# A change to a kernel

A Trainium2 kernel in raw Bass. Each change is traced through the code before it is run; then its result is given, and at the end why.

## The kernel

This version passes the check below. Parts that the changes do not touch are left out, as marked.

~~~python
from contextlib import ExitStack
import concourse.bass as bass
from concourse import mybir
F32 = mybir.dt.float32
F32R = mybir.dt.float32r
BF16 = mybir.dt.bfloat16
I32 = mybir.dt.int32
ALU = mybir.AluOpType
ACT = mybir.ActivationFunctionType
AX_X = mybir.AxisListType.X
P = 128
EPS = 1e-5
NEG = -1e30
JITTER2 = 0.02
def head_order(H):
    return [[8 * (g // 2) + g % 2 + 2 * i for i in range(4)] for g in range(H // 4)]
def spread(ap, axis, count):
    wide = ap.unsqueeze(axis)
    shape = list(wide.shape)
    shape[axis] = count
    return wide.broadcast_to(shape)
def build_decoder(nc, x, xT, ctxT, mask, wqT, wkT, wvT, woT, cwqT, cwkT, cwvT, cwoT, cbq, cbk, cbv, cbo,
                  parts, routerT, gateT, upT, down, out):
    B, S, D = x.shape
    H, DQ = 16, 64
    HC, DC = 16, 8
    E = routerT.shape[1]
    F = gateT.shape[1] // E
    NG = H // 4
    FB = F // P
    KB = E * FB
    CH = 256
    NCH = B * S // CH
    TB = CH // P
    WP = E * F // B
    GROUPS = head_order(H)
    ORDER = [("s", 0), ("s", 1), ("s", 2), ("c", 0), ("s", 3), ("c", 1), ("c", 2), ("c", 3)]
    AT_X2, AT_LOGITS, AT_CAT, AT_OUT = 1, 2, (3, 6), 7
    WIDE = 10
    assert (S, D, H * DQ, HC * DC) == (P, P, 1024, D)
    with ExitStack() as ctx:
        def sb(name, shape, dt=F32):
            return ctx.enter_context(nc.sbuf_tensor(name, shape, dt))
        def sem(name):
            return ctx.enter_context(nc.semaphore(name))
        x_tok = sb("x_tok", [P, B, D])
        xT_all = sb("xT_all", [P, (B + 2) * S])
        ctxT_all = sb("ctxT_all", [P, (B + 2) * S])
        mask_add = sb("mask_add", [P, B, S], BF16)
        raw = sb("raw", [P, 2 * E * F])
        w_raw = raw[:, 0:3 * H * DQ].rearrange("p (a c) -> p a c", a=3)
        gu_raw = raw[:].rearrange("p (a c) -> p a c", a=2)
        w_hi = sb("w_hi", [P, 3, H * DQ], F32R)
        w_lo = sb("w_lo", [P, 3, H * DQ], F32R)
        wo_sb = sb("wo_sb", [P, H * DQ // P, D])
        cwv_sb = sb("cwv_sb", [P, D])
        cwo_sb = sb("cwo_sb", [P, D])
# ... lines 58 to 120 left out
        dense_w = sb("dense_w", [P, B, E])
        w_cur = sb("w_cur", [P, TB, E])
        NS = 3
        NH = 4
        silu = probs_s[:].rearrange("p a h t -> p (a h t)")[:, 0:NS * CH].rearrange("p (a t) -> p a t", a=NS)
        hid = masked_s[:].rearrange("p a h t -> p (a h t)").rearrange("p (a t) -> p a t", a=NH)
        free_s = probsT_s[:].rearrange("p a h t -> p (a h t)")
        acc = free_s[:, 0:TB * D].rearrange("p (a d) -> p a d", a=TB)
        y_out = free_s[:, TB * D:2 * TB * D].rearrange("p (a d) -> p a d", a=TB)
        keep1, keep2, hot1, hot2, s2 = [
            free_s[:, 2 * TB * D + i * B * E:2 * TB * D + (i + 1) * B * E].rearrange("p (b e) -> p b e", b=B)
            for i in range(5)]
        stat3 = sb("stat3", [P, TB, 6])
        mv3 = sb("mv3", [P, TB, 4])
        bank = [ctx.enter_context(nc.psum_tensor(f"bank{i}", [P, 512], F32)) for i in range(8)]
        SA, SB_, SC, TA, TB_, TC, OS, OC = bank
        SCORES = (SA, SB_, SC)
        TURNED = (TA, TB_, TC)
        def k_banks(first):
            return (OC, SC) if first else (SC, TC)
        PLACE = {group: i for i, group in enumerate(ORDER)}
        GU_BANK = bank[0:4]
        Y_BANK = [bank[4], bank[6]]
        ld_xT, ld_wq, ld_wk, ld_wv, ld_x, ld_ctx, ld_mask, ld_wo, ld_cw, ld_gu, ld_down = [
            sem(f"ld_{n}") for n in "xT wq wk wv x ctx mask wo cw gu down".split()]
        cw_ready = sem("cw_ready")
        stored = sem("stored")
        consts = sem("consts")
        mask_set = sem("mask_set")
        ones_set = sem("ones_set")
        w_hi_done = sem("w_hi_done")
        w_lo_done = sem("w_lo_done")
        gu_split = sem("gu_split")
        (x_split, qk_proj, qk_evac, v_proj, v_evac, rec_s, cat_norm, catT_ps, catT_evac, wo_s, res1_done, stat1_done,
         aggr1_done, var1_done, pow1_done, x1_ready) = [sem(n) for n in (
             "x_split qk_proj qk_evac v_proj v_evac rec_s cat_norm catT_ps catT_evac wo_s res1_done stat1_done "
             "aggr1_done var1_done pow1_done x1_ready").split()]
        scored = {k: sem(f"scored_{k}") for k in "sc"}
        maxed = {k: sem(f"maxed_{k}") for k in "sc"}
        exped = {k: sem(f"exped_{k}") for k in "sc"}
        turned = {k: sem(f"turned_{k}") for k in "sc"}
        turned_evac = {k: sem(f"turned_evac_{k}") for k in "sc"}
        mixed = {k: sem(f"mixed_{k}") for k in "sc"}
        (ctx_ready, ctx_copied, mask_ready, ck_proj, cv_proj, ck_evac, cv_evac, x1T_ps, x1T_evac, cq_proj, cq_evac, k_hi_done,
         q_hi_done, x1bo_done, stack_k, stack_q, rec_c, ccat_norm) = [sem(n) for n in (
             "ctx_ready ctx_copied mask_ready ck_proj cv_proj ck_evac cv_evac x1T_ps x1T_evac cq_proj cq_evac k_hi_done "
             "q_hi_done x1bo_done stack_k stack_q rec_c ccat_norm").split()]
        (ccatT_ps, ccatT_evac, wo_c, res2_done, stat2_done, aggr2_done, var2_done, pow2_done, x2_ready, x2T_ps,
         x2T_evac, logit_ps, logit_evac, x2_split) = [sem(n) for n in (
             "ccatT_ps ccatT_evac wo_c res2_done stat2_done aggr2_done var2_done pow2_done x2_ready x2T_ps "
             "x2T_evac logit_ps logit_evac x2_split").split()]
        (r_step, r_exp_in, r_exp, dense_ready, w_cur_set, acc_set, gated, silued, hid_done, down_ps, combined, chained,
         stat3_done, aggr3_done, var3_done, pow3_done, y_ready) = [sem(n) for n in (
             "r_step r_exp_in r_exp dense_ready w_cur_set acc_set gated silued hid_done down_ps combined chained "
             "stat3_done aggr3_done var3_done pow3_done y_ready").split()]
        def wait(eng, s, value):
            if not isinstance(value, int) or value > 0:
                eng.wait_ge(s, value)
        def wait_apart(eng, *waits):
            waits = [(s, v if isinstance(v, int) else eng.snap(eng.to_reg(v), min_val=0)) for s, v in waits]
            eng.wait_ge(consts, 2)
            for s, v in waits:
                wait(eng, s, v)
        def slots(eng, slot):
            slot(0, 0, True, False, False)
            slot(1, 1, True, True, False)
            with eng.Fori(1, B // 2) as pair:
                slot(pair * 2, 0, True, True, True)
                slot(pair * 2 + 1, 1, True, True, True)
            slot(B, 0, False, True, True)
            slot(B + 1, 1, False, False, True)
        block = ctx.enter_context(nc.Block())
        @block.sync
        def _(sp):
            sp.dma_start(xT_all[:, 0:B * S], xT).then_inc(ld_xT, 16)
            sp.dma_start(w_raw[:, 0, :], wqT).then_inc(ld_wq, 16)
            sp.dma_start(w_raw[:, 2, :], wvT).then_inc(ld_wv, 16)
            sp.dma_start(wo_sb[:], woT).then_inc(ld_wo, 16)
            sp.dma_start(cwqk_raw[:, 0], cwqT).then_inc(ld_cw, 16)
            sp.dma_start(cwqk_raw[:, 1], cwkT).then_inc(ld_cw, 16)
            sp.dma_start(cwv_sb[:], cwvT).then_inc(ld_cw, 16)
            sp.dma_start(cwo_sb[:], cwoT).then_inc(ld_cw, 16)
            sp.dma_start(cb[:, 0], cbq).then_inc(ld_cw, 16)
            sp.dma_start(cb[:, 1], cbk).then_inc(ld_cw, 16)
            sp.dma_start(part[:], parts).then_inc(ld_cw, 16)
            sp.dma_start(cbrow[:, 0, :], cbv.rearrange("(a d) -> a d", a=1).broadcast_to([P, D])).then_inc(ld_cw, 16)
            sp.dma_start(cbrow[:, 1, :], cbo.rearrange("(a d) -> a d", a=1).broadcast_to([P, D])).then_inc(ld_cw, 16)
            sp.dma_start(router_sb[:], routerT).then_inc(ld_cw, 16)
            sp.wait_ge(w_lo_done, 3)
            sp.dma_start(gu_raw[:, 0, :], gateT).then_inc(ld_gu, 16)
            sp.dma_start(gu_raw[:, 1, :], upT).then_inc(ld_gu, 16)
            sp.dma_start(down_sb[:], down).then_inc(ld_down, 16)
            for c in range(NCH):
                for tb in range(TB):
                    b = c * TB + tb
                    sp.wait_ge(y_ready, b + 1)
                    sp.dma_start(out[b], y_out[:, tb, :]).then_inc(stored, 16)
            sp.wait_ge(stored, 16 * B)
        @block.gpsimd
        def _(pool):
            def split_x(n):
                wait_apart(pool, (v_proj, 2 * n), (ld_xT, 16))
                src = xT_all[:, bass.ds(n * S, 2 * S)]
                pool.tensor_copy(x_hi[:], src).then_inc(x_split, 1)
                wait_apart(pool, (x_split, n + 1))
                pool.tensor_tensor(x_lo[:], src, x_hi[:].bitcast(F32), ALU.subtract).then_inc(x_split, 1)
            def split_ctx(n):
                wait_apart(pool, (ck_proj, n), (ld_ctx, 16))
                src = ctxT_all[:, bass.ds(n * S, 2 * S)]
                pool.tensor_copy(ctx_hi[:], src).then_inc(ctx_ready, 1)
                wait_apart(pool, (ctx_ready, n + 1))
                pool.tensor_tensor(ctx_lo[:], src, ctx_hi[:].bitcast(F32), ALU.subtract).then_inc(ctx_ready, 1)
            pool.memset(xT_all[:, B * S:], 0.0)
            pool.memset(ctxT_all[:, B * S:], 0.0)
            pool.memset(ident[:], 0.0)
            pool.memset(causal[:], 0.0)
            pool.memset(minus_half[:], -0.5)
            for e in range(E):
                last = pool.memset(pos[:, :, e:e + 1], float(e - E))
            last.then_inc(consts, 1)
            pool.wait_ge(consts, 1)
            pool.affine_select(out=ident[:], in_=ident[:], compare_op=ALU.not_equal, fill=1.0,
                               base=0, pattern=[[-1, P]], channel_multiplier=1)
            pool.affine_select(out=causal[:], in_=causal[:], compare_op=ALU.is_ge, fill=NEG,
                               base=0, pattern=[[-1, P]], channel_multiplier=1).then_inc(consts, 1)
            split_x(0)
            pool.wait_ge(ld_cw, 160)
            pool.tensor_scalar(cwq_sb[:], cwqk_raw[:, 0], DC ** -0.5, None, ALU.mult)
            pool.tensor_scalar(cbq_sb[:], cb[:, 0], DC ** -0.5, None, ALU.mult)
            pool.tensor_copy(cwk_hi[:], cwqk_raw[:, 1]).then_inc(cw_ready, 1)
            pool.wait_ge(cw_ready, 1)
            pool.tensor_tensor(cwk_lo[:], cwqk_raw[:, 1], cwk_hi[:].bitcast(F32), ALU.subtract).then_inc(cw_ready, 1)
            split_ctx(0)
            pool.wait_ge(ld_mask, 16)
            pool.tensor_scalar(mask_add[:], mask_all, 0.0, NEG, ALU.is_equal, ALU.mult).then_inc(mask_set, 1)
            def slot(n, odd, do_self, do_cross, do_post):
                m, l = n - 1, n - 2
                if do_cross:
                    pool.wait_ge(x1_ready, m + 1)
                    wait(pool, res2_done, m)
                    pool.tensor_tensor(x1bo[:], x1[:], cbrow[:, 1, :], ALU.add).then_inc(x1bo_done, 1)
                if do_post:
                    pool.wait_ge(var2_done, l + 1)
                    pool.tensor_tensor(mv2[:, 3:4], mv2[:, 2:3], minus_half[:, 0:1], ALU.pow).then_inc(pow2_done, 1)
                if do_self:
                    pool.wait_ge(ld_gu, 32)
                    raw = gu_raw[:, :, bass.ds(n * WP, WP)]
                    hi, lo = gu_hi[:, :, bass.ds(n * WP, WP)], gu_lo[:, :, bass.ds(n * WP, WP)]
                    pool.tensor_copy(hi, raw).then_inc(gu_split, 1)
                    wait_apart(pool, (gu_split, 2 * n + 1))
                    pool.tensor_tensor(lo, raw, hi.bitcast(F32), ALU.subtract).then_inc(gu_split, 1)
                    if odd:
                        split_x(n + 1)
                        split_ctx(n + 1)
                    else:
                        wait_apart(pool, (cv_proj, n))
                        pool.tensor_copy(ctx_cur[:], ctxT_all[:, bass.ds(n * S, 2 * S)]).then_inc(ctx_copied, 2)
                if do_post:
                    wait_apart(pool, (x2_ready, l + 1))
                    pool.tensor_copy(x2_all[:, bass.ds(l, 1), :].rearrange("p a d -> p (a d)"), x2_cur[:])
                    wait_apart(pool, (x2T_evac, l + 1))
                    hi, lo = x2T_hi[:, bass.ds(l * S, S)], x2T_lo[:, bass.ds(l * S, S)]
                    pool.tensor_copy(hi, x2T_cur[:]).then_inc(x2_split, 1)
                    wait_apart(pool, (x2_split, 2 * l + 1))
                    pool.tensor_tensor(lo, x2T_cur[:], hi.bitcast(F32), ALU.subtract).then_inc(x2_split, 1)
                if do_self:
                    wait_apart(pool, (maxed["c"], NG * n), (mask_set, 1))
                    pool.tensor_copy(mask_cur[:], mask_add[:, bass.ds(n, 1), :].rearrange("p a d -> p (a d)"))\
                        .then_inc(mask_ready, 1)
                    pool.wait_ge(var1_done, n + 1)
                    pool.tensor_tensor(mv1[:, 3:4], mv1[:, 2:3], minus_half[:, 0:1], ALU.pow).then_inc(pow1_done, 1)
            slots(pool, slot)
            for c in range(NCH):
                for tb in range(TB):
                    pool.wait_ge(var3_done, c * TB + tb + 1)
                    pool.tensor_tensor(mv3[:, tb, 3:4], mv3[:, tb, 2:3], minus_half[:, 0:1],
                                       ALU.pow).then_inc(pow3_done, 1)
        @block.scalar
        def _(act):
            act.dma_start(w_raw[:, 1, :], wkT).then_inc(ld_wk, 16)
            act.dma_start(ctxT_all[:, 0:B * S], ctxT).then_inc(ld_ctx, 16)
            act.dma_start(mask_all, mask.rearrange("b q t -> q b t")).then_inc(ld_mask, 16)
            act.dma_start(x_tok[:], x.rearrange("b q d -> q b d")).then_inc(ld_x, 16)
            for i, (ld, scale) in enumerate(((ld_wq, DQ ** -0.5), (ld_wk, 1.0), (ld_wv, 1.0))):
                act.wait_ge(ld, 16)
                act.activation(w_hi[:, i, :], w_raw[:, i, :], ACT.Copy, scale=scale).then_inc(w_hi_done, 1)
            def exp(kind, g, n):
                masked, probs, nmax = (masked_s, probs_s, nmax_s) if kind == "s" else (masked_c, probs_c, nmax_c)
                act.wait_ge(maxed[kind], NG * n + g + 1)
                wait(act, turned[kind], NG * n + g - 1)
                for i in range(4):
                    last = act.activation(probs[:, g % 2, i, :], masked[:, g % 2, i, :], ACT.Exp, scale=-1.0,
                                          bias=nmax[:, 4 * g + i:4 * g + i + 1])
                last.then_inc(exped[kind], 1)
            def slot(n, odd, do_self, do_cross, do_post):
                m, l = n - 1, n - 2
                def evac_qk(p):
                    act.wait_ge(qk_proj, 4 * n + p + 1)
                    act.copy(qkT[:, :, p, :], (SA, SB_)[p % 2][:].rearrange("p (a c) -> p a c", a=2)).then_inc(qk_evac, 1)
                def evac_x1T():
                    act.wait_ge(x1T_ps, m + 1)
                    act.copy(x1T[:], TB_[:, 0:S]).then_inc(x1T_evac, 1)
                def round_q():
                    if do_cross:
                        act.wait_ge(cq_evac, m + 1)
                        wait(act, stack_q, m)
                        act.activation(q_hi[:], q_f[:], ACT.Copy, scale=part[:, 0:1]).then_inc(q_hi_done, 1)
                def evac_v(c, b):
                    act.wait_ge(v_proj, 2 * n + c + 1)
                    act.copy(v_sb[:, 8 * c:8 * c + 8, 0:DQ], b[:].rearrange("p (h v) -> p h v", v=DQ)).then_inc(v_evac, 1)
                order = [(k, g, n if k == "s" else m) for k, g in ORDER]
                live = {"s": do_self, "c": do_cross}
                def at(i):
                    if live[order[i][0]]:
                        exp(*order[i])
                first = isinstance(n, int) and n == 0
                def evac_k(a):
                    wait(act, stack_k, n)
                    if first:
                        act.wait_ge(cw_ready, 2)
                    act.wait_ge(ck_proj, n + a + 1)
                    for c in range(2):
                        s = 2 * a + c
                        last = act.activation(k_f[:, s, :], k_banks(first)[a][:, c * 2 * S:(c + 1) * 2 * S], ACT.Identity,
                                              bias=cb[:, 1, s:s + 1])
                    last.then_inc(ck_evac, 1)
                def round_k():
                    act.wait_ge(ck_evac, n + 2)
                    act.activation(k_hi[:], k_f[:], ACT.Copy, scale=part[:, 1:2]).then_inc(k_hi_done, 2)
                if do_self and not odd:
                    evac_qk(0)
                    evac_qk(1)
                    if not first:
                        evac_k(0)
                    evac_qk(2)
                    if not first:
                        evac_k(1)
                        round_k()
                    evac_qk(3)
                    if do_cross:
                        evac_x1T()
                    for p in range(4, 7):
                        evac_qk(p)
                    round_q()
                    evac_qk(7)
                    at(0)
                elif do_cross:
                    at(0)
                    evac_x1T()
                    if not odd:
                        round_q()
                elif odd:
                    at(0)
                if do_self:
                    wait(act, mixed["s"], NG * n)
                    if first:
                        act.wait_ge(ones_set, 1)
                    evac_v(0, OS)
                    at(1)
                    if odd:
                        round_q()
                    evac_v(1, TC)
                    if first:
                        evac_k(0)
                        evac_k(1)
                        round_k()
                for i in range(len(order) + 1):
                    if 2 <= i < len(order):
                        at(i)
                    if i and order[i - 1][0] == "c" and do_cross:
                        g = order[i - 1][1]
                        act.wait_ge(turned["c"], NG * m + g + 1)
                        wait(act, mixed["c"], NG * m + g - 1)
                        act.copy(probsT_c[:, g % 2].rearrange("p h t -> p (h t)"),
                                 TURNED[(i - 1) % 3][:]).then_inc(turned_evac["c"], 1)
                    if i == AT_X2 + 1 and do_post:
                        act.wait_ge(x2T_ps, l + 1)
                        act.copy(x2T_cur[:], OC[:, 0:S]).then_inc(x2T_evac, 1)
            slots(act, slot)
            act.wait_ge(r_exp_in, 1)
            act.activation(r_a[:, 4:6].rearrange("p a b e -> p (a b e)"),
                           r_a[:, 0:2].rearrange("p a b e -> p (a b e)"), ACT.Exp).then_inc(r_exp, 1)
            for c in range(NCH):
                for k in range(KB):
                    i = c * KB + k
                    act.wait_ge(gated, i + 1)
                    wait(act, hid_done, i - NS + 1)
                    act.activation(silu[:, i % NS, :], GU_BANK[i % 4][:, 0:CH], ACT.Silu).then_inc(silued, 1)
        @block.vector
        def _(dve):
            dve.memset(v_sb[:], 1.0)
            dve.memset(cv[:], 1.0).then_inc(ones_set, 1)
            dve.wait_ge(ones_set, 1)
            for i, scale in enumerate((DQ ** -0.5, 1.0, 1.0)):
                dve.wait_ge(w_hi_done, i + 1)
                dve.scalar_tensor_tensor(out=w_lo[:, i, :], in0=w_raw[:, i, :], scalar=scale,
                                         in1=w_hi[:, i, :].bitcast(F32), op0=ALU.mult,
                                         op1=ALU.subtract).then_inc(w_lo_done, 1)
            def group_max(kind, g, n):
                masked, nmax, add = (masked_s, nmax_s, causal) if kind == "s" else (masked_c, nmax_c, mask_cur)
                waits = [(scored[kind], NG * n + g + 1), (exped[kind], NG * n + g - 1)]
                if kind == "c" and g == 0:
                    waits.append((mask_ready, n + 1))
                wait_apart(dve, *waits)
                for i in range(4):
                    last = dve.tensor_tensor_reduce(
                        out=masked[:, g % 2, i, :], in0=SCORES[PLACE[kind, g] % 3][:, i * S:(i + 1) * S], in1=add[:], scale=-1.0,
                        scalar=3e38, op0=ALU.add, op1=ALU.min, accum_out=nmax[:, 4 * g + i:4 * g + i + 1])
                last.then_inc(maxed[kind], 1)
            def evac_turned(kind, g, n):
                if kind == "c":
                    return
                dve.wait_ge(turned["s"], NG * n + g + 1)
                wait(dve, mixed["s"], NG * n + g - 1)
                dve.tensor_copy(probsT_s[:, g % 2].rearrange("p h t -> p (h t)"), TURNED[PLACE[kind, g] % 3][:])\
                    .then_inc(turned_evac["s"], 1)
            def normalise_s(g, n):
                o = OS[:, 0:4 * (DQ + 1)].rearrange("p (h v) -> p h v", h=4)
                dve.wait_ge(mixed["s"], NG * n + g + 1)
                r = rsum_s[:, 4 * g:4 * g + 4]
                dve.reciprocal(r, o[:, :, DQ]).then_inc(rec_s, 1)
                dve.wait_ge(rec_s, NG * n + g + 1)
                dve.tensor_tensor(cat[:, g], o[:, :, 0:DQ], spread(r, 2, DQ),
                                  ALU.mult).then_inc(cat_norm, 1)
            def evac_catT(a, n):
                dve.wait_ge(catT_ps, 2 * n + a + 1)
                dve.tensor_copy(catT[:, 4 * a:4 * a + 4, :].rearrange("p c t -> p (c t)"), TC[:]).then_inc(catT_evac, 1)
            def statistics(res, stat, mv, sems, n):
                res_done, stat_done, aggr_done, var_done = sems
                dve.wait_ge(res_done, n + 1)
                dve.bn_stats(stat, res).then_inc(stat_done, 1)
                wait_apart(dve, (stat_done, n + 1))
                dve.bn_aggr(mv[:, 0:2], stat).then_inc(aggr_done, 1)
                dve.wait_ge(aggr_done, n + 1)
                dve.tensor_scalar(mv[:, 2:3], mv[:, 1:2], EPS, None, ALU.add).then_inc(var_done, 1)
            def slot(n, odd, do_self, do_cross, do_post):
                m, l = n - 1, n - 2
                order = [(k, g, n if k == "s" else m) for k, g in ORDER]
                live = {"s": do_self, "c": do_cross}
                def at(i, f):
                    if 0 <= i < len(order) and live[order[i][0]]:
                        f(*order[i])
                def stack_of_q():
                    dve.wait_ge(q_hi_done, m + 1)
                    wait(dve, scored["c"], NG * m)
                    dve.scalar_tensor_tensor(out=q_stack[:], in0=q_f[:], scalar=part[:, 2:3], in1=q_hi[:].bitcast(F32),
                                             op0=ALU.mult, op1=ALU.add).then_inc(stack_q, 1)
                if odd:
                    at(0, group_max)
# ... lines 470 to 474 left out
                if do_post:
                    dve.wait_ge(wo_c, l + 1)
                    dve.wait_ge(x1bo_done, l + 1)
                    dve.tensor_tensor(res2[:], OC[:, 0:D], x1bo[:], ALU.add).then_inc(res2_done, 1)
                    statistics(res2[:], stat2[:], mv2, (res2_done, stat2_done, aggr2_done, var2_done), l)
                if do_cross:
# ... lines 481 to 483 left out
                    dve.tensor_tensor(q_f[:], SC[:].rearrange("p (s t) -> p s t", s=4), spread(cbq_sb[:], 2, S),
                                      ALU.add).then_inc(cq_evac, 1)
                if do_cross and odd:
                    dve.wait_ge(cv_proj, m + 2)
                    dve.wait_ge(ld_cw, 160)
                    wait(dve, mixed["c"], NG * m)
                    for a in range(2):
                        last = dve.tensor_tensor(cv[:, a * HC:(a + 1) * HC, 0:DC],
# ... lines 492 to 499 left out
                for i in range(len(order) + 1):
                    at(i, evac_turned)
                    at(i + 2, group_max)
                    if i == AT_X2 - 1 and do_post:
                        dve.wait_ge(pow2_done, l + 1)
                        dve.tensor_scalar(x2_cur[:], res2[:], mv2[:, 0:1], mv2[:, 3:4], ALU.subtract,
                                          ALU.mult).then_inc(x2_ready, 1)
                    if i >= 1 and order[i - 1][0] == "s" and do_self:
                        normalise_s(order[i - 1][1], n)
# ... lines 509 to 514 left out
                if do_self and not odd:
                    dve.wait_ge(k_hi_done, n + 2)
                    wait(dve, scored["c"], NG * n)
                    dve.scalar_tensor_tensor(out=k_stack[:], in0=k_f[:], scalar=part[:, 3:4], in1=k_hi[:].bitcast(F32),
                                             op0=ALU.mult, op1=ALU.add).then_inc(stack_k, 2)
                if do_self:
                    dve.wait_ge(wo_s, n + 1)
                    dve.wait_ge(ld_x, 16)
                    dve.tensor_tensor(res1[:], OS[:, 0:D], x_tok[:, bass.ds(n, 1), :].rearrange("p a d -> p (a d)"),
                                      ALU.add).then_inc(res1_done, 1)
                    statistics(res1[:], stat1[:], mv1, (res1_done, stat1_done, aggr1_done, var1_done), n)
                if do_cross:
# ... lines 527 to 530 left out
                    dve.tensor_tensor(ccat[:], o[:, :, 0:DC], spread(rsum_c[:], 2, DC),
                                      ALU.mult).then_inc(ccat_norm, 1)
                if do_self:
                    dve.wait_ge(pow1_done, n + 1)
                    wait(dve, x1T_ps, n)
                    wait(dve, x1bo_done, n)
                    dve.tensor_scalar(x1[:], res1[:], mv1[:, 0:1], mv1[:, 3:4], ALU.subtract,
                                      ALU.mult).then_inc(x1_ready, 1)
            slots(dve, slot)
            steps = [0]
            def step(ins):
                steps[0] += 1
                ins.then_inc(r_step, 1)
                dve.wait_ge(r_step, steps[0])
# ... lines 545 to 547 left out
            def wide(v):
                return spread(v, 2, E)
            tt = dve.tensor_tensor
            dve.wait_ge(logit_evac, B)
            def one_hot(dst, scores, top):
                step(tt(dst, scores, wide(top), ALU.is_equal))
                step(tt(dst, dst, pos[:], ALU.mult))
                step(dve.tensor_reduce(i1, dst, AX_X, ALU.min))
                step(tt(dst, pos[:], wide(i1), ALU.is_equal))
            def far(dst, diff, top):
                step(dve.scalar_tensor_tensor(out=dst, in0=s, scalar=-1.0, in1=s, op0=ALU.mult, op1=ALU.max))
                step(tt(dst, dst, wide(top), ALU.max))
                step(dve.scalar_tensor_tensor(out=dst, in0=dst, scalar=-JITTER2, in1=diff, op0=ALU.mult,
                                              op1=ALU.is_le))
# ... lines 562 to 578 left out
            step(dve.reciprocal(z2, z2))
            step(tt(hot1[:], hot1[:], wide(z1), ALU.mult))
            step(tt(hot2[:], hot2[:], wide(z2), ALU.mult))
            step(tt(dense_w[:], hot1[:], hot2[:], ALU.add))
            def hidden(i):
                dve.wait_ge(silued, i + 1)
                wait(dve, down_ps, (i // FB) - NH // FB + 1)
                dve.tensor_tensor(hid[:, i % NH, :], silu[:, i % NS, :], GU_BANK[i % 4][:, CH:2 * CH],
                                  ALU.mult).then_inc(hid_done, 1)
            def combine(c, e):
                ce = c * E + e
                dve.wait_ge(down_ps, ce + 1)
                for tb in range(TB):
                    b = c * TB + tb
                    if e == 0:
                        wait(dve, y_ready, b - TB + 1)
                    else:
                        dve.wait_ge(combined, (ce - 1) * TB + tb + 1)
                    dve.scalar_tensor_tensor(out=acc[:, tb, :], in0=Y_BANK[ce % 2][:, tb * P:(tb + 1) * P],
                                             scalar=dense_w[:, b, e:e + 1],
                                             in1=x2_all[:, b, :] if e == 0 else acc[:, tb, :],
                                             op0=ALU.mult, op1=ALU.add).then_inc(combined, 1)
            for c in range(NCH):
                for e in range(E):
                    for fb in range(FB):
                        hidden((c * E + e) * FB + fb)
                    if e >= 1:
                        combine(c, e - 1)
                combine(c, E - 1)
                for tb in range(TB):
                    b = c * TB + tb
                    dve.wait_ge(combined, (c * E + E - 1) * TB + tb + 1)
                    dve.bn_stats(stat3[:, tb, :], acc[:, tb, :]).then_inc(stat3_done, 1)
                    dve.wait_ge(stat3_done, b + 1)
                    dve.bn_aggr(mv3[:, tb, 0:2], stat3[:, tb, :]).then_inc(aggr3_done, 1)
                    dve.wait_ge(aggr3_done, b + 1)
                    dve.tensor_scalar(mv3[:, tb, 2:3], mv3[:, tb, 1:2], EPS, None, ALU.add).then_inc(var3_done, 1)
                for tb in range(TB):
                    b = c * TB + tb
                    dve.wait_ge(pow3_done, b + 1)
                    wait(dve, stored, 16 * (b - TB + 1) if b < TB else 16 * c * TB)
                    dve.tensor_scalar(y_out[:, tb, :], acc[:, tb, :], mv3[:, tb, 0:1], mv3[:, tb, 3:4],
                                      ALU.subtract, ALU.mult).then_inc(y_ready, 1)
        @block.tensor
        def _(pe):
            def split_product(dst, w, xs, start=True):
                (wh, wl), (xh, xl) = w, xs
                pe.matmul(dst, wh, xh, start=start, stop=False)
                pe.matmul(dst, wh, xl, start=False, stop=False)
                return pe.matmul(dst, wl, xh, start=False, stop=True)
            def keep_warm(times):
                for _ in range(times):
                    pe.matmul(OC[:], x_hi[:, 0:S], w_hi[:, 2, 0:512], start=True, stop=True)
            def score_s(g, n, half):
                b = SCORES[PLACE["s", g] % 3]
                if not half and g < 2:
                    pe.wait_ge(qk_evac, 4 * n + 7 + g)
                for i, h in enumerate(GROUPS[g]):
                    rows, toks = slice(64 * (h % 2), 64 * (h % 2) + 64), slice(half * S, (half + 1) * S)
                    last = pe.matmul(b[:, i * S:(i + 1) * S], qkT[rows, 0, h // 2, toks], qkT[rows, 1, h // 2, toks],
                                     start=True, stop=True)
                last.then_inc(scored["s"], 1)
            def score_c(j, m, half):
                b = SCORES[PLACE["c", j] % 3]
                if j == 0:
                    pe.wait_ge(stack_q, m + 1)
                    pe.wait_ge(stack_k, m + 2 - half)
                rows = slice(32 * j, 32 * j + 32)
                for i in range(4):
                    last = pe.matmul(b[:, i * S:(i + 1) * S], q_stack[rows, i, :],
                                     k_stack[rows, i, half * S:(half + 1) * S], start=True, stop=True)
                last.then_inc(scored["c"], 1)
            def turn(kind, g, n):
                probs = probs_s if kind == "s" else probs_c
                b = TURNED[PLACE[kind, g] % 3]
                pe.wait_ge(exped[kind], NG * n + g + 1)
                for i in range(4):
                    last = pe.transpose(b[:, i * S:(i + 1) * S], probs[:, g % 2, i, :], ident[:])
                last.then_inc(turned[kind], 1)
            def mix_s(g, n):
                pe.wait_ge(turned_evac["s"], NG * n + g + 1)
                if g == 0:
                    pe.wait_ge(v_evac, 2 * n + 2)
                else:
                    pe.wait_ge(cat_norm, NG * n + g)
                for i, h in enumerate(GROUPS[g]):
                    last = pe.matmul(OS[:, i * (DQ + 1):(i + 1) * (DQ + 1)], probsT_s[:, g % 2, i, :], v_sb[:, h, :],
                                     start=True, stop=True)
                last.then_inc(mixed["s"], 1)
            def mix_c(j, m, half):
                pe.wait_ge(turned_evac["c"], NG * m + j + 1)
                for i in range(4):
                    h = 4 * j + i
                    last = pe.matmul(OC[:, h * (DC + 1):(h + WIDE) * (DC + 1)], probsT_c[:, j % 2, i, :],
                                     cv[:, half * HC + h:half * HC + h + WIDE, :].rearrange("p h v -> p (h v)"),
                                     start=True, stop=True)
                last.then_inc(mixed["c"], 1)
            def turn_cat(a, n):
                pe.wait_ge(cat_norm, NG * n + 2 * a + 2)
                for i in range(4):
                    g, half = 2 * a + i // 2, i % 2
                    last = pe.transpose(TC[:, i * P:(i + 1) * P],
                                        cat[:, g, 2 * half:2 * half + 2, :].rearrange("p h v -> p (h v)"), ident[:])
                last.then_inc(catT_ps, 1)
            def slot(n, odd, do_self, do_cross, do_post):
                m, l = n - 1, n - 2
                first = isinstance(n, int) and n == 0
                def project_qk(p):
                    b = (SA, SB_)[p % 2]
                    if p == 0:
                        pe.wait_ge(x_split, n + 2)
                        if first:
                            pe.wait_ge(w_lo_done, 2)
                            pe.wait_ge(consts, 2)
                    if p >= 2:
                        pe.wait_ge(qk_evac, 4 * n + p - 1)
                    cols = slice(p * P, (p + 1) * P)
                    for a in range(2):
                        last = split_product(b[:, a * 2 * S:(a + 1) * 2 * S], (w_hi[:, a, cols], w_lo[:, a, cols]),
                                             (x_hi[:], x_lo[:]))
                    last.then_inc(qk_proj, 1)
                def project_v(c):
                    b = (OS, TC)[c]
                    if first:
                        pe.wait_ge(w_lo_done, 3)
                    if c == 0:
                        wait(pe, res1_done, n)
                    elif not odd and not first:
                        pe.wait_ge(ck_evac, n + 2)
                    cols, toks = slice(c * 512, (c + 1) * 512), slice(odd * S, (odd + 1) * S)
                    pe.matmul(b[:], x_hi[:, toks], w_hi[:, 2, cols], start=True, stop=False)
                    pe.matmul(b[:], x_hi[:, toks], w_lo[:, 2, cols], start=False, stop=False)
                    pe.matmul(b[:], x_lo[:, toks], w_hi[:, 2, cols], start=False, stop=True).then_inc(v_proj, 1)
                def turn_ccat():
                    pe.wait_ge(ccat_norm, l + 1)
                    pe.transpose(TB_[:, 0:S], ccat[:].rearrange("p h v -> p (h v)"), ident[:]).then_inc(ccatT_ps, 1)
                def project_out_c():
                    pe.wait_ge(ccatT_evac, l + 1)
                    pe.matmul(OC[:, 0:D], ccatT[:], cwo_sb[:], start=True, stop=True).then_inc(wo_c, 1)
                def turn_x1():
                    pe.wait_ge(x1_ready, m + 1)
                    if do_post:
                        pe.wait_ge(ccatT_evac, l + 1)
                    pe.transpose(TB_[:, 0:S], x1[:], ident[:]).then_inc(x1T_ps, 1)
                def turn_x2():
                    pe.wait_ge(x2_ready, l + 1)
                    pe.transpose(OC[:, 0:S], x2_cur[:], ident[:]).then_inc(x2T_ps, 1)
                def project_kc(a):
                    b = k_banks(first)[a]
                    pe.wait_ge(ctx_ready, n + 2)
                    if first:
                        pe.wait_ge(cw_ready, 2)
                    for c in range(2):
                        s = 2 * a + c
                        last = split_product(b[:, c * 2 * S:(c + 1) * 2 * S], (cwk_hi[:, s, :], cwk_lo[:, s, :]),
                                             (ctx_hi[:], ctx_lo[:]))
                    last.then_inc(ck_proj, 1)
                def project_vc():
                    pe.wait_ge(x1T_evac, m + 1)
                    pe.wait_ge(ctx_copied, m + 2)
                    for a in range(2):
                        last = pe.matmul(TB_[:, a * D:(a + 1) * D], ctx_cur[:, a * S:(a + 1) * S], cwv_sb[:], start=True,
                                         stop=True)
                    last.then_inc(cv_proj, 2)
                def project_qc():
                    pe.wait_ge(x1T_evac, m + 1)
                    if do_self and not odd:
                        pe.wait_ge(ck_evac, n + 1)
                    for s in range(4):
                        last = pe.matmul(SC[:, s * S:(s + 1) * S], cwq_sb[:, s, :], x1T[:], start=True, stop=True)
                    last.then_inc(cq_proj, 1)
                order = [(k, g, n if k == "s" else m) for k, g in ORDER]
                live = {"s": do_self, "c": do_cross}
                def score(i):
                    if i < len(order):
                        kind, g, row = order[i]
                        if i == 2 and do_cross:
                            pe.wait_ge(cq_evac, m + 1)
                        if live[kind]:
                            (score_s if kind == "s" else score_c)(g, row, odd if kind == "s" else 1 - odd)
# ... lines 759 to 809 left out
                for i in range(len(order) + 1):
# ... lines 811 to 838 left out
                    if i == AT_OUT and do_self:
                        pe.wait_ge(catT_evac, 2 * n + 2)
                        if first:
                            pe.wait_ge(ld_wo, 16)
                        for k in range(2 * NG):
                            last = pe.matmul(OS[:, 0:D], catT[:, k, :], wo_sb[:, k, :], start=(k == 0),
# ... lines 845 to 847 left out
            def gate_up(c, k):
                i = c * KB + k
                b = GU_BANK[i % 4]
                wait(pe, hid_done, i - 3)
                toks = slice(c * CH, (c + 1) * CH)
                cols = slice(k * P, (k + 1) * P)
                for a in range(2):
                    last = split_product(b[:, a * CH:(a + 1) * CH], (gu_hi[:, a, cols], gu_lo[:, a, cols]),
                                         (x2T_hi[:, toks], x2T_lo[:, toks]))
                last.then_inc(gated, 1)
            def down_product(c, e):
                ce = c * E + e
                pe.wait_ge(hid_done, (ce + 1) * FB)
                wait(pe, combined, TB * (ce - 1))
                for tb in range(TB):
                    for fb in range(FB):
                        i = ce * FB + fb
                        last = pe.matmul(Y_BANK[ce % 2][:, tb * P:(tb + 1) * P],
                                         hid[:, i % NH, tb * P:(tb + 1) * P], down_sb[:, e * FB + fb, :],
                                         start=(fb == 0), stop=(fb == FB - 1))
                last.then_inc(down_ps, 1)
            pe.wait_ge(x2_split, 2 * B)
            pe.wait_ge(gu_split, 2 * B)
            pe.wait_ge(ld_down, 16)
            pe.wait_ge(exped["c"], NG * B)
            for c in range(NCH):
# ... lines 874 to 879 left out
def kernel(**inputs):
# ... lines 881 to 884 left out
    B, S, D = a["x"].shape
    w_o = a["L0_attn_w_o"]
    H, DQ, _ = a["L0_attn_w_q"].shape
    E, F, _ = a["L0_ffn_w_gate"].shape
    order = [h for group in head_order(H) for h in group]
    wo_rows = w_o.T.reshape(H, DQ, D)[order].reshape(H * DQ // P, P, D)
    down = a["L0_ffn_w_down"].transpose(0, 2, 1).reshape(E * F // P, P, D)
# ... lines 892 to 920 left out
    args = [nc.dram_tensor(f"in_{k}", v.shape, mybir.dt.from_np(v.dtype), kind="ExternalInput").ap()
            for k, v in laid.items()]
    out = nc.dram_tensor("out_0", (B, S, D), F32, kind="ExternalOutput").ap()
# ... lines 924 to 927 left out
~~~

## The check

Each version is built for the chip and then run in the instruction-level simulator with its race detector on. The run must end, and the outputs must be finite and agree with the reference within bounds. A version can fail by a data race, a semaphore race, a deadlock, NaN or inf, wrong values, a read of memory that it has not written, or a refusal by the build. The simulator fills memory that was never written with NaN and refuses most reads of bytes that still belong to an earlier tile. The race detector takes semaphore waits and drains, with what follows from them, as order. Queue order serves between TensorE's matmuls and transposes, except in the row-tile case below; on another engine it does not order a compute instruction's write after an earlier compute instruction's read, whatever the distance. It also counts as data races, when nothing orders them, two engines on one PSUM bank and 32-partition quadrant, reads included; two matmuls from different row tiles of one tiling mode into one bank and quadrant; and two Pool instructions in which different Q7 cores both read or both write the same 16 partitions, the cores being counted from each operand's start partition. A wait on an engine's compute instruction covers its earlier compute instructions. Most reads of SBUF or PSUM bytes last written under another tensor's name are refused, padding included.

## Change 1, to the kernel above

~~~diff
--- before.py
+++ after.py
@@ -36,6 +36,8 @@
     GROUPS = head_order(H)
     ORDER = [("s", 0), ("s", 1), ("s", 2), ("c", 0), ("s", 3), ("c", 1), ("c", 2), ("c", 3)]
     AT_X2, AT_LOGITS, AT_CAT, AT_OUT = 1, 2, (3, 6), 7
+    W_PARTS = [(0, slice(0, 512)), (1, slice(0, 512)), (0, slice(512, 1024)), (1, slice(512, 1024)), (2, slice(0, 1024))]
+    W_SCALE = (DQ ** -0.5, 1.0, 1.0)
     WIDE = 10
     assert (S, D, H * DQ, HC * DC) == (P, P, 1024, D)
     with ExitStack() as ctx:
@@ -192,10 +194,9 @@
         block = ctx.enter_context(nc.Block())
         @block.sync
         def _(sp):
-            sp.dma_start(xT_all[:, 0:B * S], xT).then_inc(ld_xT, 16)
+            sp.dma_start(xT_all[:, 0:2 * S], xT[:, 0:2 * S]).then_inc(ld_xT, 16)
             sp.dma_start(w_raw[:, 0, :], wqT).then_inc(ld_wq, 16)
             sp.dma_start(w_raw[:, 2, :], wvT).then_inc(ld_wv, 16)
-            sp.dma_start(wo_sb[:], woT).then_inc(ld_wo, 16)
             sp.dma_start(cwqk_raw[:, 0], cwqT).then_inc(ld_cw, 16)
             sp.dma_start(cwqk_raw[:, 1], cwkT).then_inc(ld_cw, 16)
             sp.dma_start(cwv_sb[:], cwvT).then_inc(ld_cw, 16)
@@ -206,7 +207,8 @@
             sp.dma_start(cbrow[:, 0, :], cbv.rearrange("(a d) -> a d", a=1).broadcast_to([P, D])).then_inc(ld_cw, 16)
             sp.dma_start(cbrow[:, 1, :], cbo.rearrange("(a d) -> a d", a=1).broadcast_to([P, D])).then_inc(ld_cw, 16)
             sp.dma_start(router_sb[:], routerT).then_inc(ld_cw, 16)
-            sp.wait_ge(w_lo_done, 3)
+            sp.dma_start(wo_sb[:], woT).then_inc(ld_wo, 16)
+            sp.wait_ge(w_lo_done, 5)
             sp.dma_start(gu_raw[:, 0, :], gateT).then_inc(ld_gu, 16)
             sp.dma_start(gu_raw[:, 1, :], upT).then_inc(ld_gu, 16)
             sp.dma_start(down_sb[:], down).then_inc(ld_down, 16)
@@ -219,7 +221,7 @@
         @block.gpsimd
         def _(pool):
             def split_x(n):
-                wait_apart(pool, (v_proj, 2 * n), (ld_xT, 16))
+                wait_apart(pool, (v_proj, 2 * n), (ld_xT, 16 if isinstance(n, int) and n == 0 else 32))
                 src = xT_all[:, bass.ds(n * S, 2 * S)]
                 pool.tensor_copy(x_hi[:], src).then_inc(x_split, 1)
                 wait_apart(pool, (x_split, n + 1))
@@ -244,13 +246,13 @@
             pool.affine_select(out=causal[:], in_=causal[:], compare_op=ALU.is_ge, fill=NEG,
                                base=0, pattern=[[-1, P]], channel_multiplier=1).then_inc(consts, 1)
             split_x(0)
+            split_ctx(0)
             pool.wait_ge(ld_cw, 160)
             pool.tensor_scalar(cwq_sb[:], cwqk_raw[:, 0], DC ** -0.5, None, ALU.mult)
             pool.tensor_scalar(cbq_sb[:], cb[:, 0], DC ** -0.5, None, ALU.mult)
             pool.tensor_copy(cwk_hi[:], cwqk_raw[:, 1]).then_inc(cw_ready, 1)
             pool.wait_ge(cw_ready, 1)
             pool.tensor_tensor(cwk_lo[:], cwqk_raw[:, 1], cwk_hi[:].bitcast(F32), ALU.subtract).then_inc(cw_ready, 1)
-            split_ctx(0)
             pool.wait_ge(ld_mask, 16)
             pool.tensor_scalar(mask_add[:], mask_all, 0.0, NEG, ALU.is_equal, ALU.mult).then_inc(mask_set, 1)
             def slot(n, odd, do_self, do_cross, do_post):
@@ -299,11 +301,12 @@
         def _(act):
             act.dma_start(w_raw[:, 1, :], wkT).then_inc(ld_wk, 16)
             act.dma_start(ctxT_all[:, 0:B * S], ctxT).then_inc(ld_ctx, 16)
+            act.dma_start(xT_all[:, 2 * S:B * S], xT[:, 2 * S:B * S]).then_inc(ld_xT, 16)
             act.dma_start(mask_all, mask.rearrange("b q t -> q b t")).then_inc(ld_mask, 16)
             act.dma_start(x_tok[:], x.rearrange("b q d -> q b d")).then_inc(ld_x, 16)
-            for i, (ld, scale) in enumerate(((ld_wq, DQ ** -0.5), (ld_wk, 1.0), (ld_wv, 1.0))):
-                act.wait_ge(ld, 16)
-                act.activation(w_hi[:, i, :], w_raw[:, i, :], ACT.Copy, scale=scale).then_inc(w_hi_done, 1)
+            for i, cols in W_PARTS:
+                act.wait_ge((ld_wq, ld_wk, ld_wv)[i], 16)
+                act.activation(w_hi[:, i, cols], w_raw[:, i, cols], ACT.Copy, scale=W_SCALE[i]).then_inc(w_hi_done, 1)
             def exp(kind, g, n):
                 masked, probs, nmax = (masked_s, probs_s, nmax_s) if kind == "s" else (masked_c, probs_c, nmax_c)
                 act.wait_ge(maxed[kind], NG * n + g + 1)
@@ -355,7 +358,6 @@
                     evac_qk(2)
                     if not first:
                         evac_k(1)
-                        round_k()
                     evac_qk(3)
                     if do_cross:
                         evac_x1T()
@@ -383,7 +385,8 @@
                     if first:
                         evac_k(0)
                         evac_k(1)
-                        round_k()
+                if do_self and not odd:
+                    round_k()
                 for i in range(len(order) + 1):
                     if 2 <= i < len(order):
                         at(i)
@@ -411,10 +414,10 @@
             dve.memset(v_sb[:], 1.0)
             dve.memset(cv[:], 1.0).then_inc(ones_set, 1)
             dve.wait_ge(ones_set, 1)
-            for i, scale in enumerate((DQ ** -0.5, 1.0, 1.0)):
-                dve.wait_ge(w_hi_done, i + 1)
-                dve.scalar_tensor_tensor(out=w_lo[:, i, :], in0=w_raw[:, i, :], scalar=scale,
-                                         in1=w_hi[:, i, :].bitcast(F32), op0=ALU.mult,
+            for done, (i, cols) in enumerate(W_PARTS):
+                dve.wait_ge(w_hi_done, done + 1)
+                dve.scalar_tensor_tensor(out=w_lo[:, i, cols], in0=w_raw[:, i, cols], scalar=W_SCALE[i],
+                                         in1=w_hi[:, i, cols].bitcast(F32), op0=ALU.mult,
                                          op1=ALU.subtract).then_inc(w_lo_done, 1)
             def group_max(kind, g, n):
                 masked, nmax, add = (masked_s, nmax_s, causal) if kind == "s" else (masked_c, nmax_c, mask_cur)
@@ -598,27 +601,33 @@
                                              scalar=dense_w[:, b, e:e + 1],
                                              in1=x2_all[:, b, :] if e == 0 else acc[:, tb, :],
                                              op0=ALU.mult, op1=ALU.add).then_inc(combined, 1)
-            for c in range(NCH):
-                for e in range(E):
-                    for fb in range(FB):
-                        hidden((c * E + e) * FB + fb)
-                    if e >= 1:
-                        combine(c, e - 1)
-                combine(c, E - 1)
-                for tb in range(TB):
-                    b = c * TB + tb
-                    dve.wait_ge(combined, (c * E + E - 1) * TB + tb + 1)
-                    dve.bn_stats(stat3[:, tb, :], acc[:, tb, :]).then_inc(stat3_done, 1)
-                    dve.wait_ge(stat3_done, b + 1)
-                    dve.bn_aggr(mv3[:, tb, 0:2], stat3[:, tb, :]).then_inc(aggr3_done, 1)
-                    dve.wait_ge(aggr3_done, b + 1)
-                    dve.tensor_scalar(mv3[:, tb, 2:3], mv3[:, tb, 1:2], EPS, None, ALU.add).then_inc(var3_done, 1)
-                for tb in range(TB):
-                    b = c * TB + tb
-                    dve.wait_ge(pow3_done, b + 1)
-                    wait(dve, stored, 16 * (b - TB + 1) if b < TB else 16 * c * TB)
-                    dve.tensor_scalar(y_out[:, tb, :], acc[:, tb, :], mv3[:, tb, 0:1], mv3[:, tb, 3:4],
-                                      ALU.subtract, ALU.mult).then_inc(y_ready, 1)
+            def statistics_of_y(c, tb):
+                b = c * TB + tb
+                dve.wait_ge(combined, (c * E + E - 1) * TB + tb + 1)
+                dve.bn_stats(stat3[:, tb, :], acc[:, tb, :]).then_inc(stat3_done, 1)
+                dve.wait_ge(stat3_done, b + 1)
+                dve.bn_aggr(mv3[:, tb, 0:2], stat3[:, tb, :]).then_inc(aggr3_done, 1)
+                dve.wait_ge(aggr3_done, b + 1)
+                dve.tensor_scalar(mv3[:, tb, 2:3], mv3[:, tb, 1:2], EPS, None, ALU.add).then_inc(var3_done, 1)
+            def normalise_y(c, tb):
+                b = c * TB + tb
+                dve.wait_ge(pow3_done, b + 1)
+                wait(dve, stored, 16 * TB * c)
+                dve.tensor_scalar(y_out[:, tb, :], acc[:, tb, :], mv3[:, tb, 0:1], mv3[:, tb, 3:4],
+                                  ALU.subtract, ALU.mult).then_inc(y_ready, 1)
+            for c in range(NCH + 1):
+                for i in range(KB if c < NCH else TB + 2):
+                    if c < NCH:
+                        hidden(c * KB + i)
+                    if c and i == 1:
+                        combine(c - 1, E - 1)
+                    if c and 2 <= i < 2 + TB:
+                        statistics_of_y(c - 1, i - 2)
+                    if c and i == 1 + TB:
+                        for tb in range(TB):
+                            normalise_y(c - 1, tb)
+                    if c < NCH and i % FB == FB - 1 and i > FB:
+                        combine(c, i // FB - 1)
         @block.tensor
         def _(pe):
             def split_product(dst, w, xs, start=True):
@@ -688,8 +697,9 @@
                     if p == 0:
                         pe.wait_ge(x_split, n + 2)
                         if first:
-                            pe.wait_ge(w_lo_done, 2)
                             pe.wait_ge(consts, 2)
+                    if first and p in (0, 4):
+                        pe.wait_ge(w_lo_done, 2 if p == 0 else 4)
                     if p >= 2:
                         pe.wait_ge(qk_evac, 4 * n + p - 1)
                     cols = slice(p * P, (p + 1) * P)
@@ -700,7 +710,7 @@
                 def project_v(c):
                     b = (OS, TC)[c]
                     if first:
-                        pe.wait_ge(w_lo_done, 3)
+                        pe.wait_ge(w_lo_done, 5)
                     if c == 0:
                         wait(pe, res1_done, n)
                     elif not odd and not first:
~~~

### Trace

1. The diff, hunk by hunk.
 - Constants: W_PARTS (five (matrix, column) pieces) and W_SCALE.
 - SP: the xT load shrinks to `xT_all[:, 0:2 * S]`, still 16 on ld_xT. The wo load moves last, and the wait before the gate/up loads goes from w_lo_done 3 to 5.
 - Pool: split_x waits ld_xT 16 for n = 0 and 32 otherwise; split_ctx(0) moves ahead of the cw work.
 - ACT: a new DMA of `xT_all[:, 2 * S:B * S]` also adds 16 to ld_xT; the w_hi loop runs in five pieces; round_k moves after evac_v.
 - DVE: w_lo is made in five pieces; the last chunk loop is rebuilt around statistics_of_y and normalise_y.
 - PE: w_lo_done waits become 2 at p = 0, 4 at p = 4 and 5 before V.

2. The weight pieces. ACT writes (0, 0:512), (1, 0:512), (0, 512:1024), (1, 512:1024), (2, all), and w_hi_done counts 1 to 5. DVE waits `done + 1` and w_lo_done follows. project_qk uses `cols = slice(p * P, (p + 1) * P)`: p = 0..3 reads columns 0..511 of matrices 0 and 1, covered by w_lo_done 2. p = 4..7 reads 512..1023, covered by 4. project_v waits 5. Each w_lo piece is written after its w_hi piece, so w_hi is covered too. Does the gate/up load overwrite w_raw too early? `sp.wait_ge(w_lo_done, 5)` covers every DVE read, and each DVE piece waited for ACT's read. Closed. keep_warm's call sites are left out.

3. The wo load. Its only printed reader waits `pe.wait_ge(ld_wo, 16)`, and one DMA increments ld_wo. Moving it later on the queue does not alter that.

4. split_ctx(0) moved earlier. It waits ck_proj 0 (skipped) and ld_ctx 16. ctxT_all is loaded by a single ACT DMA with its own semaphore. Its second instruction waits ctx_ready 1, and PE waits 2. Nothing between depends on the cw copies. Closed.

5. round_k moved. It waits `ck_evac, n + 2`, and both evac_k calls precede it in an even do_self slot, first or not. `part` is loaded under ld_cw, and evac_k at the first slot waits cw_ready 2, which Pool raises after ld_cw 160. DVE's stack waits `k_hi_done, n + 2` after its loop, while PE's project_v(1) needs only ck_evac, so the later position makes no printed cycle. k_hi is overwritten only after evac_k waited `stack_k, n`. Closed.

6. The split xT load. SP issues the first DMA at once with `.then_inc(ld_xT, 16)`. ACT issues three DMAs without any wait, the third being `act.dma_start(xT_all[:, 2 * S:B * S], xT[:, 2 * S:B * S]).then_inc(ld_xT, 16)`. So two DMAs on two issuing queues are in flight on one semaphore whose total is 32. Pool's `wait_apart(pool, (v_proj, 2 * n), (ld_xT, 16 if ...))` at n = 0 asks for only 16.
 - Can 16 be reached without the first DMA having landed? If ACT's DMA finishes first, ld_xT is 16 while columns 0..255 are still arriving. A mixture, such as 10 from one and 6 from the other, also reaches 16.
 - Is there an order between them? `wait_apart` also waits consts 2, which Pool itself raises; it orders neither DMA. v_proj at 0 is skipped. ACT has no wait before issuing, and SP does not hold it back. The Trainium skill's DMA page says that all queues run on the same 16 engines, that completion is not FIFO, and that with two DMAs in flight on one semaphore a wait for the first count can pass before the first has landed, an effect observed on chip.
 - Other multi-load semaphores for comparison: ld_cw takes 10 loads and is waited at 160, ld_gu two at 32; those are full totals and unambiguous. The 16 on ld_xT is a partial one. For n = 2 the 32 is the full total and sound.
 The wait of 16 can therefore be met by different increments. Nothing printed closes it, and the read of columns 0..255 by `pool.tensor_copy(x_hi[:], src)` is left unordered with the SP write as a consequence.

7. DVE tail. hidden(c·KB) and hidden(c·KB + 1) run, then combine(c − 1, E − 1), whose down_product needs hid_done c·E·FB, already reached, and combined TB(ce − 1), done earlier. PE's gate_up waits hid_done i − 3, and two more hiddens are out, so the printed lines show no cycle; the PE issue order itself is left out. At i = 2 and 3 (TB = 2) the statistics of both blocks run; at i = 3 both normalise_y run, after both statistics.

8. The reuse of acc. combine(c, 0) comes at the end of a trip with i > FB; for FB = 2 that is i = 3, after normalise_y in the same trip. It waits `y_ready, b - TB + 1`, for c = 1 values 1 and 2, raised by those normalise calls. For c = NCH the range is TB + 2 = 4, reaching i = 1, 2, 3. stat3 and mv3 of the next chunk are rewritten only after combine(c, 0) passed y_ready. y_out: `wait(dve, stored, 16 * TB * c)` equals every store issued so far, so that count is a full one. Pool's pow3 follows var3_done in the same block order. Closed.

9. Weighing. The weights, round_k and the tail hold by their printed waits. The fault is the ld_xT wait of 16 with two unordered DMAs adding 16 each: it exists in the program's order on every schedule, at the first use of x. It is at bottom a wait that either DMA's increments can satisfy, with a stale-read data race behind it. The forecast is a semaphore race, ahead of the data race.

Verdict before the run: it fails with a semaphore race (chance of passing: 6 in 100).

### Result

The version failed with a semaphore race.

~~~text
SemaphoreRace: Pool (I-111) waits for semaphore $100 ld_xT >= 16, which can be met by SP (I-52) (incremented it to 16) and also by Activation (I-415) (incremented it to 32): on hardware the wait may pass after either.
~~~

## Trying a fix

Step 6 found this fault. I-52 is SP's load of xT_all[:, 0:2 * S] and I-415 is Activation's load of the other columns; both add 16 to ld_xT. Pool's I-111 asks for 16 of 32, so it may pass before columns 0..255 land. Each load needs its own semaphore.

~~~diff
--- before.py
+++ after.py
@@ -144,4 +144,5 @@
         GU_BANK = bank[0:4]
         Y_BANK = [bank[4], bank[6]]
+        ld_xT_rest = sem("ld_xT_rest")
         ld_xT, ld_wq, ld_wk, ld_wv, ld_x, ld_ctx, ld_mask, ld_wo, ld_cw, ld_gu, ld_down = [
             sem(f"ld_{n}") for n in "xT wq wk wv x ctx mask wo cw gu down".split()]
@@ -222,5 +223,5 @@
         def _(pool):
             def split_x(n):
-                wait_apart(pool, (v_proj, 2 * n), (ld_xT, 16 if isinstance(n, int) and n == 0 else 32))
+                wait_apart(pool, (v_proj, 2 * n), (ld_xT if isinstance(n, int) and n == 0 else ld_xT_rest, 16))
                 src = xT_all[:, bass.ds(n * S, 2 * S)]
                 pool.tensor_copy(x_hi[:], src).then_inc(x_split, 1)
@@ -302,5 +303,5 @@
             act.dma_start(w_raw[:, 1, :], wkT).then_inc(ld_wk, 16)
             act.dma_start(ctxT_all[:, 0:B * S], ctxT).then_inc(ld_ctx, 16)
-            act.dma_start(xT_all[:, 2 * S:B * S], xT[:, 2 * S:B * S]).then_inc(ld_xT, 16)
+            act.dma_start(xT_all[:, 2 * S:B * S], xT[:, 2 * S:B * S]).then_inc(ld_xT_rest, 16)
             act.dma_start(mask_all, mask.rearrange("b q t -> q b t")).then_inc(ld_mask, 16)
             act.dma_start(x_tok[:], x.rearrange("b q d -> q b d")).then_inc(ld_x, 16)
~~~

Each xT semaphore now has one DMA and one full count of 16. split_x(0) reads only the first two blocks; every later call starts at column 2 * S or beyond, so ld_xT_rest covers it, with the padding set by Pool's own earlier memset under consts. One more semaphore stays below the 256 on the core, of which some are reserved. The printed tail and round_k waits hold; the remaining risk is aliasing or PE order in left-out lines that the first failure may have hidden. Chance of passing: 85 in 100.

The patched version passed the check.

The run confirms that with one semaphore per xT load the kernel ends and agrees with the reference in the simulator; the patched version was not run on a chip. The patch cures the fault and gives up neither the split load nor an overlap. The try says that each load needs its own semaphore, which is stricter than the rule: a wait for 32 in `split_x(0)` would be sound too, though it would hold the first split until both loads had landed. The printed code shows no other wait to mend. The rebuilt tail and the moved `round_k` passed along with it, but no run tested either alone.

## Why change 1 failed

A count from two unordered loads does not say whose increments it holds, so a wait below their full total proves neither load. The race message applies this rule. Before the change, one DMA brought in all of xT, and its 16 was the full count.

A chip is exposed too: the Trainium skill's DMA page says that two DMAs in flight on one semaphore can fill a wait before the earlier has landed, with stale reads observed on trn2.

The trace in hindsight. Step 6 decided it. Three steps slip without touching the verdict. Step 1 says that the wo load moves last; it moves behind the router load, and the gate, up and down loads still follow it on SP. Step 6 says that ACT issues three DMAs without any wait; five stand before its first wait, and the xT load is the third. Step 8's `b - TB + 1` gives 1 and 2 for c = 1, as the trace says, but `16 * TB * c` counts the stores of earlier chunks, not every store issued so far: at tb = 1, SP may already have issued the store of the chunk's first block. That does no harm, since the same count was met at tb = 0, before that store could be issued.

Step 2 left keep_warm's call sites open and step 7 PE's issue order, both in left-out lines. The pass of the patched version, which keeps those hunks, settles them and the doubts over round_k and the rebuilt tail for the simulator's check only. Step 7 and step 8 took TB = 2, which the constants give. Step 8 alone also took FB = 2, as an assumption, since F is not printed.

To carry over. When one load is split into DMAs that share a semaphore, from one issuing engine or from two, check every wait below the full total. Such a wait is safe only if the increments that it does not count are ordered after the wait, or after the increments that it counts; otherwise it does not say which part has landed.
